# A change to a kernel

A Trainium2 kernel in raw Bass. Each change is traced through the code before it is run; then its result is given, and at the end why.

## The inputs

From the reference program:

~~~python
kernel_name = 'mk_gnn_resnorm_d4_gnn_r32_14f152'
~~~

The reference program's inputs, by name, type and shape:

~~~text
x: float32 [3125, 96]
src: int32 [103125]
dst: int32 [103125]
edge_attr_96: float32 [103125, 96]
L0_gnn_W_self: float32 [96, 96]
L0_gnn_W_neigh: float32 [96, 96]
L0_gnn_b: float32 [96]
L1_gnn_Wq: float32 [96, 96]
L1_gnn_bq: float32 [96]
L1_gnn_Wk: float32 [96, 96]
L1_gnn_bk: float32 [96]
L1_gnn_We: float32 [96, 96]
L1_gnn_be: float32 [96]
L1_gnn_Wv: float32 [96, 96]
L1_gnn_bv: float32 [96]
L2_gnn_weight: float32 [96, 96]
L2_gnn_bias: float32 [96]
L3_gnn_W_lin: float32 [96, 96]
L3_gnn_b_lin: float32 [96]
L3_gnn_W_root: float32 [96, 96]
L3_gnn_b_root: float32 [96]
~~~

## The kernel

This version passes the check below. Parts that the changes do not touch are left out, as marked.

~~~python
import concourse.bass as bass
from concourse import mybir
from contextlib import ExitStack
def residual_gnn_kernel(nc, x_in, src_in, dst_in, ea_in, w_self, w_neigh, w_kvq, w_edge, w_gcn, w_lin_root, out, n_nodes, n_edges):
    fp32, bf16, i32 = mybir.dt.float32, mybir.dt.bfloat16, mybir.dt.int32
    fp16, u8 = mybir.dt.float16, mybir.dt.uint8
    ALU, ACT, AX = mybir.AluOpType, mybir.ActivationFunctionType, mybir.AxisListType.X
    P = 128
    D = 96
    H = 8
    HD = D // H
    NB = x_in.shape[0] // P
    NR = NB * P
    NT = src_in.shape[1]
    G = 5
    CG = 6
    CT = G * CG
    C = NT // CT
    HT = CT // 2
    KV_RING = 3
    USED0 = KV_RING + 1
    QSCALE = float(HD) ** -0.5
    PAD_DST = 1 << 20
    LAST_BASE = NR - P
    PASSES_MAX = (n_nodes - 1) // P + 1
    NH = (n_nodes + P - 1) // P
# ... lines 27 to 32 stand in the diff
    with ctx:
        def sb(name, shape, dt=fp32):
            return ctx.enter_context(nc.sbuf_tensor(name, shape, dt))
        def pb(name, shape, dt=fp32):
            return ctx.enter_context(nc.psum_tensor(name, shape, dt))
        def sem(name):
            return ctx.enter_context(nc.semaphore(name))
        kv_tab = nc.dram_tensor("kv_tab", [NR, 2 * D], fp32, kind="Internal").ap()
        q_tab = nc.dram_tensor("q_tab", [NR, 3 * D], bf16, kind="Internal").ap()
        t2_tab = nc.dram_tensor("t2_tab", [NR, D], fp32, kind="Internal").ap()
        t3_tab = nc.dram_tensor("t3_tab", [NR, D], fp32, kind="Internal").ap()
        WA = D + 1
        WT = D + H
        sums = {0: nc.dram_tensor("sum0", [NR, WA], fp32, kind="Internal").ap(),
                1: nc.dram_tensor("sum1", [NR, WT], fp32, kind="Internal").ap(),
                2: nc.dram_tensor("sum2", [NR, WA], fp32, kind="Internal").ap(),
                3: nc.dram_tensor("sum3", [NR, WA], fp32, kind="Internal").ap()}
        tables = {0: x_in, 2: t2_tab, 3: t3_tab}
        def rows(ap):
            return ap.rearrange("(b p) d -> p b d", p=P)
        ident = sb("ident", [P, P])
# ... lines 54 to 58 left out
        ones = sb("ones", [P, P])
# ... lines 60 to 72 left out
        dst_all = sb("dst_all", [P, NT], i32)
        dst_f = sb("dst_f", [P, NT])
# ... lines 75 to 86 left out
        xa = sb("xa", [P, NB, D])
        ya = sb("ya", [P, NB, D])
        agg = sb("agg", [P, NB, WT])
        sq = agg[:, :, 0:D]
        stat = sb("stat", [P, 4, NB])
        outdeg = sb("outdeg", [P, NB])
        indeg = sb("indeg", [P, NB])
        dinv_out = sb("dinv_out", [P, NB])
        dinv_in = sb("dinv_in", [P, NB])
        parts = sb("parts", [P, NB, 3 * D + 2], bf16)
# ... lines 97 to 103 stand in the diff
            at += n
            return area[:, at - n:at]
        kv = carve(KV_RING * G * 2 * D).rearrange("p (r g d) -> p r g d", r=KV_RING, g=G)
        oh = carve(2 * G * P).rearrange("p (u g n) -> p u g n", u=2, g=G)
        ea = carve(KV_RING * G * P).rearrange("p (r n) -> p r n", r=KV_RING)
        prod = carve(2 * G * D).rearrange("p (u n) -> p u n", u=2)
        r3 = area[:, (KV_RING * 2 * D + 2 * P) * G:][:, 0:NB * D].rearrange("p (b d) -> p b d", d=D)
        block_b = area[:, 0:NH * P].bitcast(bf16).rearrange("p (u h n) -> p u h n", u=2, h=NH)
        BR = 4
# ... lines 113 to 115 left out
        w_self_t = sb("w_self_t", [D + 1, D])
        w_neigh_t = sb("w_neigh_t", [D, D])
        w_kvq_t = sb("w_kvq_t", [D + 1, 3 * D])
# ... lines 119 to 126 stand in the diff
        q_land = sb("q_land", [P, 3 * D], bf16)
        q_win = sb("q_win", [P, 3 * D], bf16)
# ... lines 129 to 135 stand in the diff
        Q_ps = [bank[2], bank[3]]
        T_ps = [bank[4][:, :].bitcast(bf16), bank[5][:, :].bitcast(bf16)]
# ... lines 138 to 143 stand in the diff
        s_ident = sem("ident_ready")
        s_identb = sem("identb_ready")
# ... lines 146 to 151 left out
        d_go, d_cv, d_ca, d_mm, d_ea, d_st, d_ev = (sem("dense_parts"), sem("dense_block_dve"), sem("dense_block_act"),
# ... lines 153 to 155 left out
        d_parts = sem("dense_dve_step")
# ... lines 157 to 159 left out
        class Agg:
            def __init__(self, k):
# ... lines 162 to 170 left out
                self.go = sem(n + "table_ready")
                self.step = sem(n + "dve_step")
        L = {k: Agg(k) for k in range(4)}
        A = L[1]
        A.q_ready, A.qwin = sem("L1_q_loaded"), sem("L1_q_window")
        A.ea_ready = [sem(f"L1_ea_ready{i}") for i in range(KV_RING)]
        A.e_done, A.ohT_ps, A.ohT_sb, A.q_done = sem("L1_e"), sem("L1_ohT_ps"), sem("L1_ohT_sb"), sem("L1_q")
        A.oh32, A.t1, A.t2, A.red, A.sc, A.exp, A.seg = (sem("L1_oh32"), sem("L1_t1"), sem("L1_t2"), sem("L1_red"),
# ... lines 179 to 186 stand in the diff
        sums_loaded = [sem(f"sums{k}_loaded") for k in range(4)]
        def passes(eng):
# ... lines 189 to 201 left out
        def _(sp):
# ... lines 203 to 209 left out
            for k in range(4):
                w = sums[k].shape[1]
                sp.dma_start(sums[k].rearrange("(p b) d -> p (b d)", p=P),
                             agg[:, :, :].rearrange("p b d -> p (b d)")[:, 0:NB * w]).then_inc(s_zeroed, 16)
            npass = passes(sp)
            def load_idx(a, it, c, h):
                sp.wait_ge(a.used, it * CG + h * (CG // 2) + 1)
                sp.dma_start(idx[:, h, :], src_in[:, bass.ds(c * CT + h * HT, HT)]).then_inc(a.idx_ready[h], 16)
            def aggregate(k):
                a = L[k]
                with sp.Fori(0, npass) as p:
                    with sp.Fori(0, C) as c:
                        it = sp.snap(p * C + c)
                        for h in range(2):
# ... lines 224 to 230 stand in the diff
                        it = sp.snap(p * C + c)
                        load_idx(a, it, c, 0)
                        b = sp.value_load(base_i[0:1, bass.ds(c + 1, 1)], min_val=0, max_val=LAST_BASE)
                        sp.wait_ge(a.qwin, it + 1)
                        sp.dma_start(q_land[:, :], q_tab[bass.ds(b, P), :]).then_inc(a.q_ready, 16)
                        for g in range(CG):
# ... lines 237 to 239 left out
                            sp.dma_start(ea[0:D, g % KV_RING, :],
                                         ea_in[:, bass.ds(c * (CT * P) + g * (G * P), G * P)]
                                         ).then_inc(a.ea_ready[g % KV_RING], 16)
            def load_sums(k, w):
                sp.wait_ge(sums_whole[k], 1)
                sp.dma_start(agg[:, :, 0:w], rows(sums[k])).then_inc(sums_loaded[k], 16)
            bad = load_bad(sp)
# ... lines 247 to 257 stand in the diff
                sp.wait_ge(s_t2, 1)
                sp.dma_start(rows(t2_tab), ya[:, :, :]).then_inc(s_tab2, 16)
                sp.wait_ge(s_tab2, 16)
                sp.sem_inc(L[2].go, 1)
                aggregate(2)
                load_sums(2, WA)
            with sp.If(bad):
                sp.wait_ge(s_t3, 1)
                sp.dma_start(rows(t3_tab), ya[:, :, :]).then_inc(s_tab3, 16)
                sp.wait_ge(s_tab3, 16)
                sp.sem_inc(L[3].go, 1)
                aggregate(3)
# ... lines 270 to 278 stand in the diff
            nc.gpsimd.iota(iota_i[:, :], [[1, P]], base=0, channel_multiplier=0).then_inc(s_pool, 1)
            nc.gpsimd.iota(key_i[:, :], [[1, KEYS]], base=0, channel_multiplier=0).then_inc(s_pool, 1)
            pool.wait_ge(s_pool, 1)
# ... lines 282 to 294 stand in the diff
                        it = pool.snap(p * C + c)
                        for g in range(CG):
# ... lines 297 to 323 left out
        def _(act):
# ... lines 325 to 339 left out
            def dense(m):
                def convert(b, u):
                    act.wait_ge(d_mm, b + (m * NH + 1))
# ... lines 343 to 351 stand in the diff
                        convert(i * 2 + (u + 1), 1 - u)
# ... lines 353 to 374 stand in the diff
                act.wait_ge(s_sqrt_in, roots[0])
                nc.scalar.activation(ap, ap, ACT.Sqrt).then_inc(s_sqrt, 1)
            dense(0)
            bad = load_bad(act)
# ... lines 379 to 387 stand in the diff
                    act.wait_ge(a.q_ready, (it + 1) * 16)
                    act.wait_ge(a.q_done, it * CG + 2)
                    nc.scalar.copy(q_win[:, :], q_land[:, :]).then_inc(a.qwin, 1)
                    for g in range(CG):
# ... lines 392 to 394 left out
                        nc.scalar.copy(ohT[:, u, :, :].rearrange("p g n -> p (g n)"), T_ps[u][:, 0:G * P]).then_inc(a.ohT_sb, 1)
# ... lines 396 to 403 left out
                    nc.scalar.copy(flush[:, 0:WT], acc[:, 0:WT]).then_inc(a.flush_ready, 1)
            root(dinv_out[:, :])
            root(stat[:, 2, :])
            with act.If(bad):
                act.nop()
            with act.Else():
# ... lines 410 to 416 stand in the diff
                dense(2)
            root(stat[:, 2, :])
        @block.tensor
        def _(pe):
            pe.wait_ge(s_ident, 1)
            pe.wait_ge(s_prep, 4)
            for m in range(2):
                last = nc.tensor.transpose(bank[m][0:C, 0:P], cmin[:, m * C:(m + 1) * C], ident[:, :])
            last.then_inc(s_prep_pe, 1)
            pe.wait_ge(s_prep, 8)
            for m in range(2):
                last = nc.tensor.transpose(bank[2 + m][:, 0:C], cwide[:, m, :], ident[0:C, 0:C])
# ... lines 429 to 443 left out
            with pe.Fori(0, BC // (2 * BR)) as i:
                for w in range(2 * BR):
                    window(i * (2 * BR) + w, w)
# ... lines 447 to 452 stand in the diff
                    pe.wait_ge(d_cv, n + 1)
                    pe.wait_ge(d_ev, n + 1)
                    for h in range(NH):
                        last = nc.tensor.matmul(N_o[u][:, 0:ONE + 1], block_b[:, u, h, :], parts[:, h, 0:ONE + 1],
                                                start=(h == 0), stop=(h == NH - 1))
                    last.then_inc(d_mm, 1)
                with pe.Fori(0, NH // 2) as i:
                    for u in range(2):
                        product(i * 2 + u, u)
                product(NH - 1, 0)
            def out_degrees():
# ... lines 464 to 466 left out
                with pe.Fori(0, NT // (2 * G)) as i:
                    for u in range(2):
                        pe.wait_ge(s_deg_oh, i * 2 + u + 2)
                        for j in range(G):
                            last = nc.tensor.matmul(bank[7][:, 0:NB], oh_b[:, u, j, :], oh_hi[:, u, j, :],
# ... lines 472 to 474 left out
            def aggregate(k):
                a = L[k]
                with pe.Fori(0, npass) as p:
                    with pe.Fori(0, C) as c:
                        it = pe.snap(p * C + c)
                        pe.wait_ge(a.flush_ready, p * (C + 1) + c + 1)
                        for g in range(CG):
                            r = g % KV_RING
                            pe.wait_ge(a.gathered[r], (it * 2 + g // KV_RING + 1) * (16 * G))
                            pe.wait_ge(a.oh_ready, it * CG + g + 1)
                            for j in range(G):
# ... lines 486 to 510 stand in the diff
            bad = load_bad(pe)
# ... lines 512 to 519 stand in the diff
                pe.wait_ge(a.used, n + USED0 + 1)
                pe.wait_ge(a.oh32, n + 3)
                for j in range(G):
                    last = nc.tensor.matmul(acc[:, 0:WT], oh[:, g % 2, j, :], msg[:, g % 2, j, :],
                                            start=(g == 0 and j == 0), stop=(g == CG - 1 and j == G - 1))
                last.then_inc(a.seg, 1)
            with pe.Fori(0, npass) as p:
                with pe.Fori(0, C) as c:
                    it = pe.snap(p * C + c)
                    for g in range(CG):
# ... lines 530 to 532 left out
                        for j in range(G):
                            last = nc.tensor.transpose(T_ps[u][:, j * P:(j + 1) * P], oh_b[:, u, j, :], ident_b[:, :])
# ... lines 535 to 545 left out
                        for j in range(G):
                            for part in range(3):
                                last = nc.tensor.matmul(Q_ps[u][:, j * D:(j + 1) * D], ohT[:, u, j, :],
                                                        q_win[:, part * D:(part + 1) * D],
                                                        start=(part == 0), stop=(part == 2))
                        last.then_inc(a.q_done, 1)
# ... lines 552 to 556 left out
            with pe.If(bad):
                out_degrees()
            with pe.If(bad):
# ... lines 560 to 567 stand in the diff
                dense(2)
        @block.vector
        def _(dve):
            class Steps:
                def __init__(self, s, base=0):
                    self.s, self.n, self.base = s, 0, base
                def __call__(self, ins):
                    self.n += 1
                    ins.then_inc(self.s, 1)
# ... lines 577 to 583 stand in the diff
            V.sem_inc(A.e_done, KV_RING)
            V.sem_inc(A.qwin, 1)
            V.sem_inc(b_wr, BR)
            V.sem_inc(b_mm, BR)
            for s_ in (d_mm, d_ev):
                V.sem_inc(s_, 2)
            for s_ in (A.oh32, A.ohT_ps, A.ohT_sb, A.q_done, A.t1, A.t2, A.seg):
                V.sem_inc(s_, 2)
            prep = Steps(s_prep)
# ... lines 593 to 617 left out
            prep(V.tensor_copy(iota_f[:, :], iota_i[:, :]))
            prep(V.tensor_copy(iota_h[:, :], key_i[:, :]))
            prep(V.memset(zero_b[:, :], 0.0))
# ... lines 621 to 627 stand in the diff
            prep(V.memset(first_i[:, :], 0))
            prep(V.tensor_copy(first_i[:, 0:BC], first_f[:, :]))
            prep(V.tensor_tensor(key[:, :].rearrange("p (c t) -> p c t", t=BT),
# ... lines 631 to 640 left out
            prep(V.tensor_scalar(dst_f[:, :], key[:, :], float(SW), float(PAD_DST), ALU.is_ge, ALU.mult))
            prep(V.tensor_tensor(dst_f[:, :], dst_f[:, :], key[:, :], ALU.add))
            prep(V.tensor_scalar(key[:, :], key[:, :], 0.0, float(PAD_DST), ALU.is_lt, ALU.mult))
# ... lines 644 to 649 stand in the diff
            def window_onehots(c, w):
# ... lines 651 to 654 left out
                for t in range(BT):
                    last = V.tensor_scalar(key_oh[:, w % BR, t, :], iota_h[:, :], key[:, bass.ds(c * BT + t, 1)], None,
                                           ALU.is_equal)
                last.then_inc(b_oh, 1)
# ... lines 659 to 669 left out
            def split(src, rest, st):
                st(V.tensor_copy(parts[:, :, HIGH:HIGH + D], src))
                st(V.tensor_tensor(rest, src, parts[:, :, HIGH:HIGH + D], ALU.subtract))
# ... lines 673 to 683 stand in the diff
                def evict(b, u):
                    n = b + m * NH
# ... lines 686 to 695 stand in the diff
                        evict(i * 2 + u, u)
                evict(NH - 1, 0)
                dve.wait_ge(d_ev, (m + 1) * NH + 2)
            def out_degrees():
# ... lines 700 to 702 left out
                V.sem_inc(s_deg_oh, 1)
                V.sem_inc(s_deg_mm, 2)
                with dve.Fori(0, NT // (2 * G)) as i:
                    for u in range(2):
                        dve.wait_ge(s_deg_mm, i * 2 + u + 1)
                        onehot(oh_b[:, u, :, :], P, lo_f, (i * 2 + u) * G)
                        onehot(oh_hi[:, u, :, :], NB, slot, (i * 2 + u) * G).then_inc(s_deg_oh, 1)
                dve.wait_ge(s_deg_mm, NT // G + 2)
                st(V.tensor_scalar(outdeg[:, :], bank[7][:, 0:NB], 1.0, None, ALU.max))
            npass = passes(dve)
            def start_pass_state(k):
                a = L[k]
                st = Steps(a.step)
                st(V.tensor_copy(slot[:, :], slot0[:, :]))
                st(V.tensor_copy(base_f[:, :], base0[0:1, :]))
# ... lines 718 to 731 stand in the diff
                dve.wait_ge(a.flushed, (p * (C + 1) + c + 1) * 16)
                V.tensor_copy(flush[:, 0:w], acc[:, 0:w]).then_inc(a.flush_ready, 1)
            def aggregate(k):
                a = L[k]
                pass_state = start_pass_state(k)
                pass_state(V.memset(kv[:, :, :, D:WA], 1.0))
                V.sem_inc(a.go, 1)
                with dve.Fori(0, npass) as p:
                    open_pass(k, p)
                    with dve.Fori(0, C) as c:
                        it = dve.snap(p * C + c)
                        for g in range(CG):
                            dve.wait_ge(a.used, it * CG + g + KV_RING)
                            onehot(oh[:, g % 2, :, :], P, slot, c * CT + g * G).then_inc(a.oh_ready, 1)
                        dve.wait_ge(a.used, (it + 1) * CG + USED0)
                        copy_window(a, p, c, it, WA)
                    close_pass(k, p)
            roots = [0]
            def root(ins):
# ... lines 751 to 784 stand in the diff
            V.tensor_copy(bad_i[:, :], bad_f[:, :]).then_inc(s_bad, 1)
            bad = load_bad(dve)
            with dve.If(bad):
                aggregate(0)
                dve.wait_ge(sums_loaded[0], 16)
            st(V.tensor_scalar(indeg[:, :], agg[:, :, D:WA].rearrange("p b o -> p (b o)"), 1.0, None, ALU.max))
            root(V.tensor_copy(dinv_in[:, :], indeg[:, :]))
# ... lines 792 to 812 stand in the diff
                dve.wait_ge(a.gathered[r], (it * 2 + g // KV_RING + 1) * (16 * G))
                pr = prod[:, u, :].rearrange("p (g d) -> p g d", g=G)
                V.tensor_tensor(pr, kv[:, r, :, 0:D], E_ps[u][:, 0:G * D].rearrange("p (g d) -> p g d", g=G),
                                ALU.mult).then_inc(a.t1, 1)
            def reduce_scores(it, g):
# ... lines 818 to 820 left out
                V.tensor_tensor(prod[:, u, :], prod[:, u, :], Q_ps[u][:, 0:G * D], ALU.mult).then_inc(a.t2, 1)
# ... lines 822 to 862 left out
            dve.wait_ge(sums_loaded[1], 16)
            with dve.If(bad):
                out_degrees()
            root(V.tensor_scalar(dinv_out[:, :], outdeg[:, :], 1.0, None, ALU.max))
# ... lines 867 to 900 stand in the diff
    import numpy as np
# ... lines 902 to 904 left out
    P, NR, NT, E, N = 128, 26 * 128, 810, 103125, 3125
# ... lines 906 to 936 left out
~~~

## The check

Each version is built for the chip and then run in the instruction-level simulator with its race detector on. The run must end, and the outputs must be finite and agree with the reference within bounds. A version can fail by a data race, a semaphore race, a deadlock, NaN or inf, wrong values, a read of memory that it has not written, or a refusal by the build. The simulator fills memory that was never written with NaN and refuses most reads of bytes that still belong to an earlier tile. The race detector takes semaphore waits and drains, with what follows from them, as order. Queue order serves between TensorE's matmuls and transposes, except in the row-tile case below; on another engine it does not order a compute instruction's write after an earlier compute instruction's read, whatever the distance. It also counts as data races, when nothing orders them, two engines on one PSUM bank and 32-partition quadrant, reads included; two matmuls from different row tiles of one tiling mode into one bank and quadrant; and two Pool instructions in which different Q7 cores both read or both write the same 16 partitions, the cores being counted from each operand's start partition. A wait on an engine's compute instruction covers its earlier compute instructions. Most reads of SBUF or PSUM bytes last written under another tensor's name are refused, padding included.

## Change 1, to the kernel above

~~~diff
--- before.py
+++ after.py
@@ -27,6 +27,7 @@
     SW = 16
     BT = 3
     BC = NT // BT
+    NP = NB // 2
     KEYS = NH * SW
     ACT_H = 15
     ctx = ExitStack()
@@ -97,7 +98,7 @@
         MID, LOW, HIGH, ONE = 0, D, 2 * D, 3 * D
         counts = sb("counts", [P, NH, NH * P], u8)
         area = sb("area", [P, NB * 3 * D])
-        kvq = area[:, :].rearrange("p (b d) -> p b d", d=3 * D)
+        kv_new = area[:, 0:NB * 2 * D].rearrange("p (b d) -> p b d", d=2 * D)
         at = 0
         def carve(n):
             nonlocal at
@@ -119,8 +120,9 @@
         w_edge_t = sb("w_edge_t", [D + 1, D])
         w_gcn_t = sb("w_gcn_t", [D + 1, D])
         w_lr_t = sb("w_lr_t", [D + 1, 2 * D])
-        xs = sb("xs", [P, 2, 2 * D])
-        xT = sb("xT", [D + 1, 2, 2 * P])
+        xs = sb("xs", [P, 2, 4, D])
+        xT = sb("xT", [D + 1, 2, 4 * P])
+        bn = sb("bn", [P, NB, 6])
         idx = sb("idx", [P, 2, HT], i32)
         oh_b = sb("oh_b", [P, 2, G, P], bf16)
         ohT = sb("ohT", [P, 2, G, P], bf16)
@@ -129,7 +131,7 @@
         sc = sb("sc", [P, 2, G * H])
         msg = sb("msg", [P, 2, G, WT])
         flush = sb("flush", [P, WT])
-        lo_f = sb("lo_f", [P, NT])
+        lo_f = dst_f
         oh_hi = sb("oh_hi", [P, 2, G, NB], bf16)
         bank = [pb(f"bank{i}", [P, 512]) for i in range(8)]
         E_ps = [bank[0], bank[1]]
@@ -138,6 +140,7 @@
         acc = bank[6]
         N_t = [bank[0], bank[1]]
         N_o = [bank[2], bank[3]]
+        N_2 = [bank[4], bank[5]]
         s_in_x, s_in_e, s_in_w, s_zeroed = sem("in_x"), sem("in_e"), sem("in_w"), sem("zeroed")
         s_zeros = sem("zeros_ready")
         s_pool = sem("pool_step")
@@ -179,8 +182,13 @@
                                                          sem("L1_scores"), sem("L1_exp"), sem("L1_segment"))
         n_go, n_staged, n_tr, n_xT = sem("node_input"), sem("node_staged"), sem("node_transposed"), sem("node_xT")
         n_mm, n_ev, n_step = sem("node_product"), sem("node_evicted"), sem("node_dve_step")
+        n_ea, n_bn, n_split = sem("node_evicted_act"), sem("node_statistics"), sem("node_split_step")
+        s_kv_stored, s_q_stored = sem("kv_rows_stored"), sem("q_rows_stored")
+        s_pool_split, d_free = sem("pool_split_step"), sem("dense_area_free")
+        d_tail, s_scaled = sem("dense_residual"), sem("edge_sums_scaled")
+        SPLIT = 5
         s_sqrt_in, s_sqrt = sem("sqrt_input"), sem("sqrt_done")
-        s_kvq, s_t2, s_t3, s_final = sem("kvq_ready"), sem("t2_ready"), sem("t3_ready"), sem("final_ready")
+        s_t2, s_t3, s_final = sem("t2_ready"), sem("t3_ready"), sem("final_ready")
         s_stored = sem("stored")
         s_waited = sem("waited")
         sums_whole = [sem(f"sums{k}_whole") for k in range(4)]
@@ -224,7 +232,7 @@
                             load_idx(a, it, c, h)
             def attention():
                 a = A
-                sp.wait_ge(a.go, 2)
+                sp.wait_ge(a.go, 1)
                 with sp.Fori(0, npass) as p:
                     wait_alone(sp, a.pass_ready, p + 1)
                     with sp.Fori(0, C) as c:
@@ -247,11 +255,13 @@
             with sp.If(bad):
                 aggregate(0)
                 load_sums(0, WA)
-            sp.wait_ge(s_kvq, 1)
-            sp.dma_start(rows(kv_tab), kvq[:, :, 0:2 * D]).then_inc(s_stored, 16)
-            sp.dma_start(rows(q_tab), parts[:, :, 0:3 * D]).then_inc(s_stored, 16)
-            sp.wait_ge(s_stored, 32)
-            sp.sem_inc(L[1].go, 1)
+            with sp.Fori(0, NP) as i:
+                sp.wait_ge(n_ea, i + 3)
+                sp.dma_start(rows(kv_tab)[:, bass.ds(i * 2, 2), :], kv_new[:, bass.ds(i * 2, 2), :]).then_inc(s_kv_stored, 16)
+                sp.wait_ge(n_split, i * SPLIT + SPLIT)
+                sp.dma_start(rows(q_tab)[:, bass.ds(i * 2, 2), :],
+                             parts[:, bass.ds(i * 2, 2), 0:3 * D]).then_inc(s_q_stored, 16)
+            sp.wait_ge(s_q_stored, 16 * NP)
             attention()
             load_sums(1, WT)
             with sp.If(bad):
@@ -270,9 +280,11 @@
                 load_sums(3, WA)
             sp.wait_ge(s_final, 1)
             full = n_nodes // P
-            sp.dma_start(out[0:full * P, :].rearrange("(b p) d -> p b d", p=P), xa[:, 0:full, :]).then_inc(s_stored, 16)
+            sp.dma_start(out[0:NP * P, :].rearrange("(b p) d -> p b d", p=P), xa[:, 0:NP, :]).then_inc(s_stored, 16)
+            sp.wait_ge(s_final, 2)
+            sp.dma_start(out[NP * P:full * P, :].rearrange("(b p) d -> p b d", p=P), xa[:, NP:full, :]).then_inc(s_stored, 16)
             sp.dma_start(out[full * P:n_nodes, :], xa[0:n_nodes - full * P, full, :]).then_inc(s_stored, 16)
-            sp.wait_ge(s_stored, 64)
+            sp.wait_ge(s_stored, 48)
         @block.gpsimd
         def _(pool):
             nc.gpsimd.memset(ident[:, :], 0.0).then_inc(s_pool, 1)
@@ -282,13 +294,26 @@
             nc.gpsimd.affine_select(out=ident[:, :], in_=ident[:, :], compare_op=ALU.not_equal, fill=1.0, base=0,
                                     pattern=[[-1, P]], channel_multiplier=1).then_inc(s_ident, 1)
             nc.gpsimd.memset(counts[:, :, :].rearrange("p h n -> p (h n)").bitcast(i32), 0).then_inc(b_clear, 1)
+            pool.wait_ge(s_in_x, 16)
+            for n, (to, ins) in enumerate(((HIGH, xa), (None, xa), (MID, ya), (None, ya), (LOW, ya))):
+                if n:
+                    pool.wait_ge(s_pool_split, n)
+                if to is None:
+                    last = HIGH if n == 1 else MID
+                    nc.gpsimd.tensor_tensor(ya[:, :, :], ins[:, :, :], parts[:, :, last:last + D],
+                                            ALU.subtract).then_inc(s_pool_split, 1)
+                else:
+                    nc.gpsimd.tensor_copy(parts[:, :, to:to + D], ins[:, :, :]).then_inc(s_pool_split, 1)
             npass = passes(pool)
             def add_window(a, k, w, b, n):
                 pool.wait_ge(a.flush_ready, n + 1)
                 pool.dma_start(sums[k][bass.ds(b, P), :], flush[:, 0:w], accum_op=ALU.add).then_inc(a.flushed, 16)
             def run(k, table, w_row, w_sum):
                 a = L[k]
-                pool.wait_ge(a.go, 2 if k else 1)
+                if k == 1:
+                    pool.wait_ge(s_kv_stored, 16 * NP)
+                else:
+                    pool.wait_ge(a.go, 2 if k else 1)
                 with pool.Fori(0, npass) as p:
                     wait_alone(pool, a.pass_ready, p + 1)
                     with pool.Fori(0, C) as c:
@@ -343,9 +368,14 @@
                     nc.scalar.copy(block_b[:, u, 0:ACT_H, :], counts[:, 0:ACT_H, bass.ds(b * P, P)]).then_inc(d_ca, 1)
                 def evict(b, u):
                     act.wait_ge(d_mm, b + (m * NH + 3))
-                    nc.scalar.copy(agg[:, bass.ds(b, 1), 0:WA].rearrange("p o d -> p (o d)"),
-                                   N_o[u][:, HIGH:HIGH + WA]).then_inc(d_ea, 1)
-                act.wait_ge(d_go, m + 1)
+                    if m == 0:
+                        nc.scalar.copy(agg[:, bass.ds(b, 1), 0:WA].rearrange("p o d -> p (o d)"),
+                                       N_o[u][:, HIGH:HIGH + WA]).then_inc(d_ea, 1)
+                    else:
+                        nc.scalar.activation(agg[:, bass.ds(b, 1), 0:D].rearrange("p o d -> p (o d)"),
+                                             N_o[u][:, HIGH:HIGH + D], ACT.Copy,
+                                             scale=dinv_in[:, bass.ds(b, 1)]).then_inc(d_ea, 1)
+                act.wait_ge(d_free, m + 1)
                 convert(0, 0)
                 with act.Fori(0, NH // 2) as i:
                     for u in range(2):
@@ -353,22 +383,37 @@
                         evict(i * 2 + u, u)
                 evict(NH - 1, 0)
             npass = passes(act)
-            def node(m, ins):
+            def node(m, ins, out2=None):
+                def stage(i, u):
+                    act.wait_ge(n_tr, i + (m * NP + 1))
+                    for k, src in enumerate(ins):
+                        last = nc.scalar.copy(xs[:, u, 2 * k:2 * k + 2, :], src[:, bass.ds(i * 2, 2), 0:D])
+                    last.then_inc(n_staged, 1)
+                def copy_transposes(i, u):
+                    act.wait_ge(n_tr, i + (m * NP + 3))
+                    act.wait_ge(n_mm, i + (m * NP + 1))
+                    w = 2 * len(ins) * P
+                    nc.scalar.copy(xT[0:D, u, 0:w], N_t[u][0:D, 0:w]).then_inc(n_xT, 1)
+                def evict(i, u):
+                    if out2 is not None:
+                        act.wait_ge(n_mm, i + (m * NP + 3))
+                        w = out2.shape[2]
+                        nc.scalar.copy(out2[:, bass.ds(i * 2, 2), :],
+                                       N_2[u][:, 0:2 * w].rearrange("p (q d) -> p q d", q=2)).then_inc(n_ea, 1)
                 act.wait_ge(n_go, m + 1)
-                with act.Fori(0, NB // 2) as i:
+                stage(0, 0)
+                stage(1, 1)
+                copy_transposes(0, 0)
+                with act.Fori(0, NP // 2 - 1) as i:
                     for u in range(2):
-                        n = i * 2 + (u + m * NB)
-                        act.wait_ge(n_tr, n + 1)
-                        for k, src in enumerate(ins):
-                            last = nc.scalar.copy(xs[:, u, k * D:(k + 1) * D],
-                                                  src[:, bass.ds(i * 2 + u, 1), 0:D].rearrange("p o d -> p (o d)"))
-                        last.then_inc(n_staged, 1)
-                    for u in range(2):
-                        n = i * 2 + (u + m * NB)
-                        act.wait_ge(n_tr, n + 3)
-                        act.wait_ge(n_mm, n + 1)
-                        w = len(ins) * P
-                        nc.scalar.copy(xT[0:D, u, 0:w], N_t[u][0:D, 0:w]).then_inc(n_xT, 1)
+                        stage(i * 2 + (u + 2), u)
+                        copy_transposes(i * 2 + (u + 1), 1 - u)
+                        evict(i * 2 + u, u)
+                stage(NP - 1, 0)
+                for n in (NP - 3, NP - 2):
+                    copy_transposes(n + 1, (n + 1) % 2)
+                    evict(n, n % 2)
+                evict(NP - 1, 0)
             roots = [0]
             def root(ap):
                 roots[0] += 1
@@ -379,9 +424,12 @@
             root(dinv_in[:, :])
             node(0, [xa, agg])
             root(stat[:, 2, :])
-            node(1, [xa])
+            node(1, [xa], kv_new)
             a = A
             nc.scalar.preload_act_table(ACT.Exp)
+            act.wait_ge(s_kv_stored, 16 * NP)
+            nc.scalar.copy(ea[D:D + 1, :, :].rearrange("p r n -> p (r n)"),
+                           ones[D:D + 1, 0:1].broadcast_to([1, KV_RING * G * P])).then_inc(a.go, 1)
             with act.Fori(0, npass) as p:
                 with act.Fori(0, C) as c:
                     it = act.snap(p * C + c)
@@ -410,7 +458,7 @@
                 dense(1)
             node(2, [agg])
             root(stat[:, 2, :])
-            node(3, [xa])
+            node(3, [xa], r3)
             with act.If(bad):
                 act.nop()
             with act.Else():
@@ -447,6 +495,9 @@
             for w in range(BC % (2 * BR)):
                 window(BC // (2 * BR) * (2 * BR) + w, w)
             def dense(m):
+                if m == 0:
+                    pe.wait_ge(s_pool_split, 5)
+                pe.wait_ge(d_go, m + 1)
                 def product(b, u):
                     n = b + m * NH
                     pe.wait_ge(d_ca, n + 1)
@@ -486,25 +537,34 @@
                                 last = nc.tensor.matmul(acc[:, 0:WA], oh[:, g % 2, j, :], kv[:, r, j, 0:WA],
                                                         start=(g == 0 and j == 0), stop=(g == CG - 1 and j == G - 1))
                             last.then_inc(a.used, 1)
-            def node(m, widths, n_out):
+            def node(m, products):
+                ins = 1 + max(k for terms in products for k, _, _ in terms)
+                def transposes(i, u):
+                    pe.wait_ge(n_staged, i + (m * NP + 1))
+                    pe.wait_ge(n_xT, i + (m * NP + 1))
+                    for k in range(2 * ins):
+                        last = nc.tensor.transpose(N_t[u][0:D, k * P:(k + 1) * P], xs[:, u, k, :], ident[:, :])
+                    last.then_inc(n_tr, 1)
+                def product(i, u):
+                    pe.wait_ge(n_xT, i + (m * NP + 3))
+                    pe.wait_ge(n_ev, i + (m * NP + 1))
+                    if len(products) == 2:
+                        pe.wait_ge(n_ea, i + (m // 2 * NP + 1))
+                    for terms, o in zip(products, (N_o, N_2)):
+                        for q in range(2):
+                            for j, (k, w, w_rows) in enumerate(terms):
+                                n = w.shape[1]
+                                last = nc.tensor.matmul(o[u][:, q * n:(q + 1) * n],
+                                                        xT[0:w_rows, u, (2 * k + q) * P:(2 * k + q + 1) * P], w,
+                                                        start=(j == 0), stop=(j == len(terms) - 1))
+                    last.then_inc(n_mm, 1)
                 pe.wait_ge(n_go, m + 1)
-                with pe.Fori(0, NB // 2) as i:
+                transposes(0, 0)
+                with pe.Fori(0, NP // 2) as i:
                     for u in range(2):
-                        n = i * 2 + (u + m * NB)
-                        pe.wait_ge(n_staged, n + 1)
-                        pe.wait_ge(n_xT, n + 1)
-                        for k in range(len(widths)):
-                            last = nc.tensor.transpose(N_t[u][0:D, k * P:(k + 1) * P], xs[:, u, k * D:(k + 1) * D],
-                                                       ident[:, :])
-                        last.then_inc(n_tr, 1)
-                    for u in range(2):
-                        n = i * 2 + (u + m * NB)
-                        pe.wait_ge(n_xT, n + 3)
-                        pe.wait_ge(n_ev, n + 1)
-                        for k, (w, w_rows) in enumerate(widths):
-                            last = nc.tensor.matmul(N_o[u][:, 0:n_out], xT[0:w_rows, u, k * P:(k + 1) * P], w[:, :],
-                                                    start=(k == 0), stop=(k == len(widths) - 1))
-                        last.then_inc(n_mm, 1)
+                        transposes(i * 2 + (u + 1), 1 - u)
+                        product(i * 2 + u, u)
+                product(NP - 1, 0)
             dense(0)
             pe.wait_ge(s_degsum, 1)
             nc.tensor.matmul(bank[4][0:1, 0:1], degsum[:, :], ones[:, 0:1], start=True, stop=True).then_inc(s_total, 1)
@@ -512,8 +572,8 @@
             with pe.If(bad):
                 aggregate(0)
             pe.wait_ge(s_in_w, 96)
-            node(0, [(w_self_t, D + 1), (w_neigh_t, D)], D)
-            node(1, [(w_kvq_t, D + 1)], 3 * D)
+            node(0, [[(0, w_self_t[:, :], D + 1), (1, w_neigh_t[:, :], D)]])
+            node(1, [[(0, w_kvq_t[:, 2 * D:3 * D], D + 1)], [(0, w_kvq_t[:, 0:2 * D], D + 1)]])
             a = A
             def segment(it, g):
                 n = it * CG + g
@@ -560,8 +620,8 @@
                 aggregate(2)
             with pe.Else():
                 dense(1)
-            node(2, [(w_gcn_t, D + 1)], D)
-            node(3, [(w_lr_t, D + 1)], 2 * D)
+            node(2, [[(0, w_gcn_t[:, :], D + 1)]])
+            node(3, [[(0, w_lr_t[:, 0:D], D + 1)], [(0, w_lr_t[:, D:2 * D], D + 1)]])
             with pe.If(bad):
                 aggregate(3)
             with pe.Else():
@@ -577,7 +637,7 @@
                     dve.wait_ge(self.s, self.base + self.n)
             V = nc.vector
             V.memset(agg[:, :, :], 0.0).then_inc(s_zeros, 1)
-            for s_ in (n_tr, n_xT, n_mm, n_ev):
+            for s_ in (n_tr, n_xT, n_mm, n_ev, n_ea):
                 V.sem_inc(s_, 2)
             for k in range(4):
                 V.sem_inc(L[k].used, USED0)
@@ -621,7 +681,6 @@
             prep(V.memset(xT[D:D + 1, :, :], 1.0))
             prep(V.tensor_scalar(dst_all[:, :], src_all[:, :], P - 1, None, ALU.bitwise_and))
             prep(V.tensor_scalar(src_all[:, :], src_all[:, :], 7, None, ALU.logical_shift_right))
-            prep(V.tensor_copy(lo_f[:, :], dst_all[:, :]))
             prep(V.tensor_copy(lo_h[:, :], dst_all[:, :]))
             prep(V.tensor_copy(iota_6[:, :, :], iota_f[:, :].unsqueeze(2).broadcast_to([P, P, 2 * BT])))
             dve.wait_ge(s_prep_pe, 3)
@@ -644,6 +703,7 @@
             prep(V.tensor_tensor(dst_f[:, :], dst_f[:, :], key[:, :], ALU.add))
             prep(V.scalar_tensor_tensor(out=key[:, :], in0=src_all[:, :], scalar=float(SW), in1=dst_f[:, :],
                                         op0=ALU.mult, op1=ALU.add))
+            prep(V.tensor_copy(lo_f[:, :], dst_all[:, :]))
             def onehot(dst, width, vals, at):
                 return V.tensor_tensor(dst, iota_f[:, 0:width].unsqueeze(1).broadcast_to([P, G, width]),
                                        vals[:, bass.ds(at, G)].unsqueeze(2).broadcast_to([P, G, width]), ALU.is_equal)
@@ -673,11 +733,7 @@
                 st(V.tensor_copy(parts[:, :, MID:MID + D], rest))
                 st(V.tensor_tensor(rest, rest, parts[:, :, MID:MID + D], ALU.subtract))
                 st(V.tensor_copy(parts[:, :, LOW:LOW + D], rest))
-            def dense(m, src, st):
-                split(src, agg[:, :, 0:D], st)
-                st(V.memset(agg[:, NH:NB, :], 0.0))
-                st(V.memset(parts[:, :, ONE:ONE + 1], 1.0))
-                V.sem_inc(d_go, 1)
+            def dense(m, src=None, tail=None):
                 def convert(b, u):
                     dve.wait_ge(d_mm, b + (m * NH + 1))
                     V.tensor_copy(block_b[:, u, ACT_H:NH, :], counts[:, ACT_H:NH, bass.ds(b * P, P)]).then_inc(d_cv, 1)
@@ -686,10 +742,21 @@
                     row = agg[:, bass.ds(b, 1), 0:D].rearrange("p o d -> p (o d)")
                     dve.wait_ge(d_mm, n + 3)
                     dve.wait_ge(d_ea, n + 1)
-                    V.tensor_tensor(row, row, N_o[u][:, MID:MID + D], ALU.add).then_inc(d_st, 1)
+                    scale = dinv_in[:, bass.ds(b, 1)] if m else 1.0
+                    V.scalar_tensor_tensor(out=row, in0=N_o[u][:, MID:MID + D], scalar=scale, in1=row,
+                                           op0=ALU.mult, op1=ALU.add).then_inc(d_st, 1)
                     dve.wait_ge(d_st, n + 1)
-                    V.tensor_tensor(row, row, N_o[u][:, LOW:LOW + D], ALU.add).then_inc(d_ev, 1)
+                    V.scalar_tensor_tensor(out=row, in0=N_o[u][:, LOW:LOW + D], scalar=scale, in1=row,
+                                           op0=ALU.mult, op1=ALU.add).then_inc(d_ev, 1)
+                    if tail:
+                        tail(b, n)
+                V.sem_inc(d_free, 1)
                 convert(0, 0)
+                if src is not None:
+                    st = Steps(d_parts)
+                    split(src, agg[:, :, 0:D], st)
+                    st(V.memset(agg[:, NH:NB, :], 0.0))
+                V.sem_inc(d_go, 1)
                 with dve.Fori(0, NH // 2) as i:
                     for u in range(2):
                         convert(i * 2 + (u + 1), 1 - u)
@@ -718,14 +785,14 @@
                 return st
             def open_pass(k, p):
                 a = L[k]
-                st = Steps(a.step, p * 4 + 3)
+                st = Steps(a.step, p * 4 + (2 if k == 1 else 3))
                 st(V.tensor_scalar(base_i[0:1, 1:C + 1], base_f[:, :], float(LAST_BASE), None, ALU.min))
                 st(V.memset(flush[:, :], 0.0))
                 V.sem_inc(a.pass_ready, 1)
                 V.sem_inc(a.flush_ready, 1)
             def close_pass(k, p):
                 dve.wait_ge(L[k].flushed, (p + 1) * (16 * (C + 1)))
-                st = Steps(L[k].step, p * 4 + 5)
+                st = Steps(L[k].step, p * 4 + (4 if k == 1 else 5))
                 st(V.tensor_scalar(slot[:, :], slot[:, :], float(-P), None, ALU.add))
                 st(V.tensor_scalar(base_f[:, :], base_f[:, :], float(P), None, ALU.add))
             def copy_window(a, p, c, n, w):
@@ -751,34 +818,85 @@
                 roots[0] += 1
                 ins.then_inc(s_sqrt_in, 1)
                 dve.wait_ge(s_sqrt, roots[0])
-            def layer_norm(y, dst):
-                wide = stat[:, 0, :].unsqueeze(2).broadcast_to([P, NB, D])
-                st(V.tensor_reduce(stat[:, 0, :], y, AX, ALU.add))
-                st(V.tensor_scalar(stat[:, 0, :], stat[:, 0, :], 1.0 / D, None, ALU.mult))
-                st(V.tensor_tensor(y, y, wide, ALU.subtract))
-                st(V.tensor_tensor(sq, y, y, ALU.mult))
-                st(V.tensor_reduce(stat[:, 1, :], sq, AX, ALU.add))
-                root(V.tensor_scalar(stat[:, 2, :], stat[:, 1, :], 1.0 / D, 1e-5, ALU.mult, ALU.add))
+            def layer_norm(y, dst, dst_ready=None):
+                even, odd = bn[:, :, 1], bn[:, :, 4]
+                st(V.tensor_tensor(stat[:, 1, :], even, odd, ALU.subtract))
+                st(V.tensor_tensor(stat[:, 1, :], stat[:, 1, :], stat[:, 1, :], ALU.mult))
+                st(V.scalar_tensor_tensor(out=stat[:, 1, :], in0=stat[:, 1, :], scalar=D / 4, in1=bn[:, :, 2],
+                                          op0=ALU.mult, op1=ALU.add))
+                st(V.tensor_tensor(stat[:, 1, :], stat[:, 1, :], bn[:, :, 5], ALU.add))
+                roots[0] += 1
+                V.tensor_scalar(stat[:, 2, :], stat[:, 1, :], 1.0 / D, 1e-5, ALU.mult, ALU.add).then_inc(s_sqrt_in, 1)
+                st(V.tensor_tensor(stat[:, 0, :], even, odd, ALU.add))
+                st(V.tensor_scalar(stat[:, 0, :], stat[:, 0, :], 0.5, None, ALU.mult))
+                st(V.tensor_tensor(y, y, stat[:, 0, :].unsqueeze(2).broadcast_to([P, NB, D]), ALU.subtract))
+                dve.wait_ge(s_sqrt, roots[0])
                 st(V.reciprocal(stat[:, 3, :], stat[:, 2, :]))
-                st(V.tensor_tensor(dst, y, stat[:, 3, :].unsqueeze(2).broadcast_to([P, NB, D]), ALU.mult))
-            def node(m, n_out, evict):
-                with dve.Fori(0, NB // 2) as i:
+                for half in (slice(0, NP), slice(NP, NB)):
+                    ins = V.tensor_tensor(dst[:, half, :], y[:, half, :],
+                                          stat[:, 3, half].unsqueeze(2).broadcast_to([P, NP, D]), ALU.mult)
+                    if dst_ready is not None:
+                        ins.then_inc(dst_ready, 1)
+                if dst_ready is None:
+                    st.n += 1
+                    ins.then_inc(st.s, 1)
+                    dve.wait_ge(st.s, st.n)
+            def statistics(y):
+                for b in range(NB):
+                    last = V.bn_stats(bn[:, b, :], y[:, b, :])
+                st(last)
+            def node(m, evict):
+                with dve.Fori(0, NP // 2) as i:
                     for u in range(2):
-                        dve.wait_ge(n_mm, i * 2 + (u + m * NB + 3))
-                        evict(i * 2 + u, N_o[u]).then_inc(n_ev, 1)
-                dve.wait_ge(n_ev, (m + 1) * NB + 2)
+                        dve.wait_ge(n_mm, i * 2 + (u + m * NP + 3))
+                        evict(i * 2 + u, N_o[u])
+                dve.wait_ge(n_mm, NP - 1 + m * NP + 3)
+                evict(NP - 1, N_o[0])
+            def pair(ps):
+                return ps[:, 0:2 * D].rearrange("p (q d) -> p q d", q=2)
+            def residual(m):
+                def evict(i, ps):
+                    V.tensor_tensor(ya[:, bass.ds(i * 2, 2), :], xa[:, bass.ds(i * 2, 2), :], pair(ps),
+                                    ALU.add).then_inc(n_ev, 1)
+                    dve.wait_ge(n_ev, i + (m * NP + 3))
+                    for q in range(2):
+                        last = V.bn_stats(bn[:, bass.ds(i * 2 + q, 1), :].rearrange("p o n -> p (o n)"),
+                                          blk(ya, i * 2 + q))
+                    last.then_inc(n_bn, 1)
+                node(m, evict)
+                dve.wait_ge(n_bn, (m // 2 + 1) * NP)
+            def split_pairs(m, take):
+                def evict(i, ps):
+                    two = bass.ds(i * 2, 2)
+                    whole, rest = ya[:, two, :], agg[:, two, 0:D]
+                    n = i * SPLIT + m // 2 * NP * SPLIT
+                    take(whole, ps, two).then_inc(n_ev, 1)
+                    dve.wait_ge(n_ev, i + (m * NP + 3))
+                    V.tensor_copy(parts[:, two, HIGH:HIGH + D], whole).then_inc(n_split, 1)
+                    dve.wait_ge(n_split, n + 1)
+                    V.tensor_tensor(rest, whole, parts[:, two, HIGH:HIGH + D], ALU.subtract).then_inc(n_split, 1)
+                    dve.wait_ge(n_split, n + 2)
+                    V.tensor_copy(parts[:, two, MID:MID + D], rest).then_inc(n_split, 1)
+                    dve.wait_ge(n_split, n + 3)
+                    V.tensor_tensor(rest, rest, parts[:, two, MID:MID + D], ALU.subtract).then_inc(n_split, 1)
+                    dve.wait_ge(n_split, n + 4)
+                    V.tensor_copy(parts[:, two, LOW:LOW + D], rest).then_inc(n_split, 1)
+                node(m, evict)
+                dve.wait_ge(n_split, (m // 2 + 1) * NP * SPLIT)
             st = Steps(n_step)
             def blk(t, b, w=D):
                 return t[:, bass.ds(b, 1), 0:w].rearrange("p o d -> p (o d)")
-            def dense_or_edges(k, m):
-                with dve.If(bad):
-                    aggregate(k)
-                    dve.wait_ge(sums_loaded[k], 16)
-                with dve.Else():
-                    dense(m, ya[:, :, :], Steps(d_parts, 7 * (m - 1)))
-            dve.wait_ge(s_in_x, 16)
+            def wide(t):
+                return t.unsqueeze(2).broadcast_to([P, NB, D])
+            def scaled_edge_sums(k):
+                aggregate(k)
+                dve.wait_ge(sums_loaded[k], 16)
+                V.tensor_tensor(agg[:, :, 0:D], agg[:, :, 0:D], wide(dinv_in[:, :]), ALU.mult).then_inc(s_scaled, 1)
+                dve.wait_ge(s_scaled, k - 1)
             dve.wait_ge(s_zeroed, 64)
-            dense(0, xa[:, :, :], st)
+            st(V.memset(agg[:, NH:NB, :], 0.0))
+            st(V.memset(parts[:, :, ONE:ONE + 1], 1.0))
+            dense(0)
             V.reduce_sum(degsum[:, :], agg[:, :, D:WA].rearrange("p b o -> p (b o)"), AX).then_inc(s_degsum, 1)
             dve.wait_ge(s_total, 1)
             st(V.tensor_scalar(bad_f[:, :], bank[4][0:1, 0:1], float(n_edges), None, ALU.not_equal))
@@ -792,21 +910,15 @@
             st(V.reciprocal(dinv_in[:, :], dinv_in[:, :]))
             st(V.reciprocal(stat[:, 0, :], indeg[:, :]))
             dve.wait_ge(s_in_x, 16)
-            V.tensor_tensor(agg[:, :, 0:D], agg[:, :, 0:D], stat[:, 0, :].unsqueeze(2).broadcast_to([P, NB, D]),
-                            ALU.mult).then_inc(n_go, 1)
-            node(0, D, lambda b, ps: V.tensor_tensor(blk(ya, b), blk(xa, b), ps[:, 0:D], ALU.add))
+            dve.wait_ge(s_pool_split, 5)
+            V.tensor_tensor(agg[:, :, 0:D], agg[:, :, 0:D], wide(stat[:, 0, :]), ALU.mult).then_inc(n_go, 1)
+            residual(0)
             layer_norm(ya[:, :, :], xa[:, :, :])
             V.sem_inc(n_go, 1)
-            node(1, 3 * D, lambda b, ps: V.tensor_copy(blk(kvq, b, 3 * D), ps[:, 0:3 * D]))
-            q = kvq[:, :, 2 * D:3 * D]
-            st(V.tensor_scalar(q, q, QSCALE, None, ALU.mult))
-            split(q, q, st)
-            V.sem_inc(s_kvq, 1)
+            split_pairs(1, lambda whole, ps, two: V.tensor_scalar(whole, pair(ps), QSCALE, None, ALU.mult))
             a = A
-            pass_state = start_pass_state(1)
-            dve.wait_ge(s_stored, 32)
-            pass_state(V.memset(ea[D:D + 1, :, :], 1.0))
-            V.sem_inc(a.go, 1)
+            start_pass_state(1)
+            dve.wait_ge(s_kv_stored, 16 * NP)
             def scores(it, g):
                 u, r, n = g % 2, g % KV_RING, it * CG + g
                 dve.wait_ge(a.e_done, n + KV_RING + 1)
@@ -867,34 +979,46 @@
             st(V.reciprocal(dinv_out[:, :], dinv_out[:, :]))
             st(V.tensor_scalar(agg[:, :, D:WT], agg[:, :, D:WT], 1e-6, None, ALU.add))
             st(V.reciprocal(agg[:, :, D:WT], agg[:, :, D:WT]))
-            for h in range(H):
-                st(V.tensor_tensor(agg[:, :, h * HD:(h + 1) * HD], agg[:, :, h * HD:(h + 1) * HD],
-                                   agg[:, :, D + h:D + h + 1].broadcast_to([P, NB, HD]), ALU.mult))
+            for half in (slice(0, NP), slice(NP, NB)):
+                sums4 = agg[:, half, 0:D].rearrange("p b (h d) -> p b h d", h=H)
+                st(V.tensor_tensor(sums4, sums4, agg[:, half, D:WT].unsqueeze(3).broadcast_to([P, NP, H, HD]), ALU.mult))
             st(V.tensor_tensor(ya[:, :, :], agg[:, :, 0:D], xa[:, :, :], ALU.add))
+            statistics(ya)
             layer_norm(ya[:, :, :], xa[:, :, :])
-            V.tensor_tensor(ya[:, :, :], xa[:, :, :], dinv_out[:, :].unsqueeze(2).broadcast_to([P, NB, D]),
-                            ALU.mult).then_inc(s_t2, 1)
+            V.tensor_tensor(ya[:, :, :], xa[:, :, :], wide(dinv_out[:, :]), ALU.mult).then_inc(s_t2, 1)
             dve.wait_ge(s_t2, 1)
-            dense_or_edges(2, 1)
-            V.tensor_tensor(agg[:, :, 0:D], agg[:, :, 0:D], dinv_in[:, :].unsqueeze(2).broadcast_to([P, NB, D]),
-                            ALU.mult).then_inc(n_go, 1)
-            node(2, D, lambda b, ps: V.tensor_tensor(blk(ya, b), blk(xa, b), ps[:, 0:D], ALU.add))
+            with dve.If(bad):
+                scaled_edge_sums(2)
+            with dve.Else():
+                dense(1, ya[:, :, :])
+            V.sem_inc(n_go, 1)
+            residual(2)
             layer_norm(ya[:, :, :], xa[:, :, :])
             V.sem_inc(n_go, 1)
-            def evict3(b, ps):
-                V.tensor_copy(blk(r3, b), ps[:, D:2 * D])
-                return V.tensor_copy(blk(ya, b), ps[:, 0:D])
-            node(3, 2 * D, evict3)
-            V.tensor_tensor(ya[:, :, :], ya[:, :, :], dinv_in[:, :].unsqueeze(2).broadcast_to([P, NB, D]),
-                            ALU.mult).then_inc(s_t3, 1)
-            dve.wait_ge(s_t3, 1)
-            dense_or_edges(3, 2)
-            st(V.tensor_tensor(ya[:, :, :], agg[:, :, 0:D], dinv_in[:, :].unsqueeze(2).broadcast_to([P, NB, D]), ALU.mult))
-            st(V.tensor_tensor(ya[:, :, :], ya[:, :, :], r3, ALU.add))
-            st(V.tensor_scalar(ya[:, :, :], ya[:, :, :], 0.0, None, ALU.max))
-            st(V.tensor_tensor(ya[:, :, :], ya[:, :, :], xa[:, :, :], ALU.add))
-            layer_norm(ya[:, :, :], xa[:, :, :])
-            V.sem_inc(s_final, 1)
+            split_pairs(3, lambda whole, ps, two: V.tensor_tensor(
+                whole, pair(ps), dinv_in[:, two].unsqueeze(2).broadcast_to([P, 2, D]), ALU.mult))
+            st(V.memset(agg[:, NH:NB, :], 0.0))
+            dve.wait_ge(n_ea, 2 * NP + 2)
+            V.sem_inc(s_t3, 1)
+            def residual3(b, n, dense_row=True):
+                t = (n - 2 * NH) * 3
+                row = blk(ya, b)
+                if dense_row:
+                    dve.wait_ge(d_ev, n + 3)
+                V.tensor_tensor(row, blk(agg, b), blk(r3, b), ALU.add).then_inc(d_tail, 1)
+                dve.wait_ge(d_tail, t + 1)
+                V.scalar_tensor_tensor(out=row, in0=row, scalar=0.0, in1=blk(xa, b), op0=ALU.max,
+                                       op1=ALU.add).then_inc(d_tail, 1)
+                dve.wait_ge(d_tail, t + 2)
+                V.bn_stats(bn[:, bass.ds(b, 1), :].rearrange("p o n -> p (o n)"), row).then_inc(d_tail, 1)
+            with dve.If(bad):
+                scaled_edge_sums(3)
+                for b in range(NH):
+                    residual3(b, 2 * NH + b, dense_row=False)
+            with dve.Else():
+                dense(2, tail=residual3)
+            dve.wait_ge(d_tail, 3 * NH)
+            layer_norm(ya[:, :, :], xa[:, :, :], s_final)
 def kernel(x, src, dst, edge_attr_96, L0_gnn_W_self, L0_gnn_W_neigh, L0_gnn_b, L1_gnn_Wq, L1_gnn_bq, L1_gnn_Wk, L1_gnn_bk,
            L1_gnn_We, L1_gnn_be, L1_gnn_Wv, L1_gnn_bv, L2_gnn_weight, L2_gnn_bias, L3_gnn_W_lin, L3_gnn_b_lin,
            L3_gnn_W_root, L3_gnn_b_root):
~~~

### Trace

1. Hunks in order.
 - NP = 13, with NB = 26, NH = 25, NT = 810.
 - `kvq` becomes `kv_new` (area 0:4992). xs and xT double, `bn` is new, `lo_f` aliases `dst_f`, N_2 is banks 4 and 5, and there are new semaphores.
 - SP: stores pairs on s_kv_stored and s_q_stored, waits a.go 1, and stores the output in parts.
 - Pool: splits x into `parts` through ya; run(1) waits s_kv_stored.
 - ACT: `dense` waits d_free, with a scaled evict; `node` is pipelined; it writes the ones row of ea.
 - PE: d_go and pool waits; `node` works in pairs.
 - DVE: n_ea preset, lo_f copy moved, `dense`, step bases, `layer_norm` from bn_stats, `residual`, `split_pairs`, `residual3`.

2. lo_f = dst_f. The new copy `lo_f <- dst_all` comes after the `scalar_tensor_tensor` that reads dst_f into key, and each prep step waits. The printed later uses are out_degrees reads of lo_f. Whether a left-out line reads dst_f later is not printed; no printed one does.

3. Space. xs adds 1536 B, xT 2048, bn 624, and lo_f gives back 3240, so growth is 968 B. The total cannot be formed. N_t holds 4*128 = 512 fp32, exactly one bank. N_2 holds 2*192 = 384 columns.

4. Does the Pool split race? Five steps: HIGH from xa, ya = xa - HIGH, MID, ya = ya - MID, LOW. Each waits s_pool_split n. DVE writes only column ONE = 288 of `parts`, which is disjoint. PE waits s_pool_split 5 and d_go 1. DVE waits 5 before residual(0) writes ya. Every operand starts at partition 0, so each core keeps its own 16 partitions. Operands are SBUF. Ordered.

5. `dense` start. `V.sem_inc(d_free)` lets ACT fill block_b before the split ends. It follows step waits, s_t2, or the waits before s_t3. block_b is area 0:3200 and r3 is 4160:6656, disjoint. PE products still need d_go. ACT writes agg only after d_mm, hence after the split that uses agg as scratch. d_free reaches 1, 2, 3 in step with m.

6. `node` counters, presets 2. stage(i) waits n_tr i+13m+1, met by transposes i-2, so xs[u] is free. transposes(i) waits n_staged i+13m+1 (stage i) and n_xT i+13m+1 (copy i-2). product(i) waits n_xT +3 (copy i), n_ev +1 (evict i-2) and n_ea i+(m//2)*13+1. copy i waits n_tr +3 and n_mm +1.
 ACT runs stages 0, 1, copy 0; five trips give stages 2 to 11, copies 1 to 10, evicts 0 to 9; the tail does stage 12, copy 11, evict 10, copy 12, evict 11, evict 12. PE runs transposes 0 to 12, each before product i-1; product 12 is last. evict 0 needs product 0, which needs transposes 1 and copy 0, both already issued. A middle trip, product 6: copy 6 and evict 4 precede. No cycle appears.

7. PSUM bits. Within one N_o bank the q = 0 group closes before q = 1 starts; the Trainium skill's PSUM page says the start clears bits, not data, so q = 0 survives. Both terms of q accumulate in order. ACT reads banks 0/1 and 4/5 while DVE reads 2/3, so no pair of readers collides.
 Are banks 4 and 5 free for T_ps in attention? Product 12 only assures evict 10. DVE waits s_kv_stored 208, which SP reaches after n_ea 15, the last evict; PE transposes need DVE's oh_b. The printed names imply that wait, though its line is left out.

8. kv store. SP trip i waits n_ea i+3, which is 2+i+1 after evict i. Trip 12 waits 15. n_split i*5+5 is the fifth step of pair i. The waits on s_kv_stored and s_q_stored are for full totals, 208, so sharing one semaphore among in-flight DMAs is harmless. Pool gathers, ACT's ea row and DVE's attention buffers all wait 208. SP ea loads wait a.go 1 after the ones row, so PE's row D is ordered by ea_ready.

9. Attention step base. start_pass_state gives 2 steps, open 2, close 2: bases 4p+2 and 4p+4. They agree.

10. `split_pairs`. take increments n_ev to i+13m+3, then waits it. n = 5i+65(m//2), with waits n+1 to n+4; the final wait is 65 or 130. agg as scratch: node(0) staged agg before product 12 of that node, and the degree column is already consumed. In node(3), agg was staged in node(2). ya is fully written, block 25 included.

11. `layer_norm`. bn_stats on 96 elements gives 48 even and 48 odd; the sum of squares is M2e + M2o + (me-mo)^2*24, and D/4 = 24. The mean is half the sum. stat[:, 0] is written while ACT roots stat[:, 2], different bytes. The Trainium skill does not state the bn layout; columns 1, 4 and 2, 5 are taken consistently as mean and M2.

12. Dense evict. ACT scales HIGH by dinv_in, DVE adds MID*scale and LOW*scale; only one input is PSUM. The sum equals the former one after scaling. d_st, d_ea and d_ev increments are unchanged. A Copy ACTIVATE with a [P,1] scale: the skill's ScalarE page gives scale as immediate or per-partition pointer. m == 0 keeps column D for degrees.

13. residual3. n = 50+b and t = 3b; the wait d_ev n+3 = 53+b equals preset 2+50+b+1. d_tail steps are t+1, t+2, then bn. End 75. r3 is complete by `n_ea >= 28` = 2+26. In the bad branch t is the same, and s_scaled waits 1 then 2. Block 25 of bn is stale from residual(2), finite, and its xa is never stored.

14. Final store. Two halves of 13 blocks raise s_final to 1 and 2. SP stores blocks 0 to 12, then 13 to 23, then 53 rows of block 24; s_stored reaches 48. A removed s_stored use would have raised it; both former uses are gone.

15. The four-dimensional multiply per half: [128, 13, 8, 12] has three free dimensions, as the 3-D tensor_tensor layout carries. Operands share shape after broadcast. Each half is waited.

16. No fault was met. The riskiest new access is the reuse of `area` and banks 4/5 after the streamed stores, closed by `wait_ge(s_kv_stored, 16 * NP)` on Pool, ACT and DVE. The left-out lines on dst_f and total space remain the residual doubt. A pass is forecast.

Verdict before the run: it passes the check (chance of passing: 77 in 100).

### Result

The version passed the check.

## Why change 1 passed

A near version failed with a data race:

~~~text
RaceCondition: Single-core race (core 0)
READ(parts) without proper synchronization with prior op WRITE(parts) which is DVE instruction #2388, but this READ is only synchronized with DVE instructions through #2387.
Prior Instruction I-4659 : DVE TensorCopy out=[dt.bfloat16@parts_set+192:[[7540, 128], [290, 26], [1, 96]]] in=[dt.float32@ya_set:[[2496, 128], [1, 2496]]]  update:S[dense_dve_step]++1
[cut]
~~~

From that version to this one:

~~~diff
--- before.py
+++ after.py
@@ -496,9 +496,7 @@
                 window(BC // (2 * BR) * (2 * BR) + w, w)
             def dense(m):
-                if m:
-                    pe.wait_ge(d_go, m)
-                else:
+                if m == 0:
                     pe.wait_ge(s_pool_split, 5)
-                    pe.wait_ge(d_go, 1)
+                pe.wait_ge(d_go, m + 1)
                 def product(b, u):
                     n = b + m * NH
~~~

The easiest place to break was PE's entry to `dense(m)`. Within `dense(1)` the change moves the split of `ya` from before `convert(0, 0)` to after `V.sem_inc(d_free, 1)` and `convert(0, 0)`, so block conversion can overlap it. From then on only `d_go` tells PE that `parts` is complete.

DVE raises `d_go` once per dense product: to 1 in `dense(0)`, to 2 in `dense(1)` after the `split` steps, each of which is waited for, and to 3 in `dense(2)`. `pe.wait_ge(d_go, m + 1)` therefore waits for this product's increment.

The near version had `pe.wait_ge(d_go, m)` for nonzero `m`. In `dense(1)` the value 1 left by `dense(0)` satisfied it. The conversion semaphores do not cover the split, because `convert(0, 0)` precedes it. The message names this write: DVE #2388, a TensorCopy from `ya` into `parts` at +192, which is `HIGH`, updating `dense_dve_step`. The read was ordered only through #2387. The reader is not printed; it is likely the PE matmul on `parts[:, h, 0:ONE + 1]`.

The rule comes from the code and the message: a wait on a cumulative count orders a read only if its value needs the increment that follows the write. The kernel before the change kept the split safe because ACT waited `d_go` at `m + 1` before converting, and PE waits `d_ca`.

On a chip. No chip run of this version is shown, and a pass in the simulator leaves that open.

The trace in hindsight. The forecast was right. 

Step 5 came nearest to the deciding place with "PE products still need d_go", but gave no value for `m = 1`. The needed value is 2, while `dense(0)` already leaves 1, and that difference is the near version's race. Step 4 checked only `d_go` 1 for `dense(0)`. Step 16 placed the greatest risk in the reuse of `area`, not here.

The pass settles for the simulator, on the paths that ran, the open doubts on total space, on left-out readers of `dst_f` and on the bn_stats layout. Step 2 rested on unprinted lines, step 7 partly on one, and step 11 on an unstated layout.

To carry over. When a producer's writes are moved behind an early start signal, recount for each later invocation the value that the consumer waits for on the remaining cumulative semaphore, and check that an earlier invocation's increment cannot meet it.
